# A change to a kernel

A Trainium2 kernel in raw Bass. Each change is traced through the code before it is run; then its result is given, and at the end why.

## The inputs

From the reference program:

~~~python
kernel_name = 'mk_pixart_seq_d4_seqx_r8_b6b702'
~~~

The reference program's inputs, by name, type and shape:

~~~text
x: float32 [4, 256, 128]
cond_1024: float32 [4, 128]
ctx_1024: float32 [4, 256, 128]
L0_xcond_W_mod: float32 [128, 768]
L0_xcond_b_mod: float32 [768]
L0_xcond_W_qkv: float32 [128, 384]
L0_xcond_b_qkv: float32 [384]
L0_xcond_W_proj: float32 [128, 128]
L0_xcond_b_proj: float32 [128]
L0_xcond_W_qc: float32 [128, 128]
L0_xcond_b_qc: float32 [128]
L0_xcond_W_kvc: float32 [128, 256]
L0_xcond_b_kvc: float32 [256]
L0_xcond_W_cproj: float32 [128, 128]
L0_xcond_b_cproj: float32 [128]
L0_xcond_W_mlp1: float32 [128, 512]
L0_xcond_b_mlp1: float32 [512]
L0_xcond_W_mlp2: float32 [512, 128]
L0_xcond_b_mlp2: float32 [128]
L1_xcond_adaln_w: float32 [128, 768]
L1_xcond_adaln_b: float32 [768]
L1_xcond_qkv_w: float32 [128, 384]
L1_xcond_qkv_b: float32 [384]
L1_xcond_sa_proj_w: float32 [128, 128]
L1_xcond_sa_proj_b: float32 [128]
L1_xcond_q_w: float32 [128, 128]
L1_xcond_q_b: float32 [128]
L1_xcond_kv_w: float32 [128, 256]
L1_xcond_kv_b: float32 [256]
L1_xcond_ca_proj_w: float32 [128, 128]
L1_xcond_ca_proj_b: float32 [128]
L1_xcond_fc1_w: float32 [128, 512]
L1_xcond_fc1_b: float32 [512]
L1_xcond_fc2_w: float32 [512, 128]
L1_xcond_fc2_b: float32 [128]
L2_xcond_Wq: float32 [128, 128]
L2_xcond_bq: float32 [128]
L2_xcond_Wkv: float32 [128, 256]
L2_xcond_bkv: float32 [256]
L2_xcond_Wp: float32 [128, 128]
L2_xcond_bp: float32 [128]
L2_xcond_Wss_q: float32 [128, 256]
L2_xcond_bss_q: float32 [256]
L2_xcond_Wss_kv: float32 [128, 256]
L2_xcond_bss_kv: float32 [256]
L3_xcond_w_ada: float32 [128, 1152]
L3_xcond_b_ada: float32 [1152]
L3_xcond_w_qkv: float32 [128, 384]
L3_xcond_b_qkv: float32 [384]
L3_xcond_w_so: float32 [128, 128]
L3_xcond_b_so: float32 [128]
L3_xcond_w_q: float32 [128, 128]
L3_xcond_b_q: float32 [128]
L3_xcond_w_kv: float32 [128, 256]
L3_xcond_b_kv: float32 [256]
L3_xcond_w_co: float32 [128, 128]
L3_xcond_b_co: float32 [128]
L3_xcond_w_m1: float32 [128, 1024]
L3_xcond_b_m1: float32 [1024]
L3_xcond_w_m2: float32 [512, 128]
L3_xcond_b_m2: float32 [128]
~~~

## The kernel

This version passes the check below. Parts that the changes do not touch are left out, as marked.

~~~python
from contextlib import ExitStack
import numpy as np
import concourse.bass as bass
from concourse import mybir
ALU = mybir.AluOpType
ACT = mybir.ActivationFunctionType
AX_X = mybir.AxisListType.X
F32 = mybir.dt.float32
F32R = mybir.dt.float32r
BF16 = mybir.dt.bfloat16
B, N, D = 4, 256, 128
NH, HD = 16, 8
P = 128
NT = N // P
WIN, SHIFT = 64, 32
SCALE = float(HD) ** -0.5
FAR = 2.0 ** 100
GONE = 2.0 ** 100
WEIGHTS = [
    ("L0_xcond_W_mod", 6), ("L0_xcond_W_qkv", 3), ("L0_xcond_W_proj", 1), ("L0_xcond_W_qc", 1),
    ("L0_xcond_W_kvc", 2), ("L0_xcond_W_cproj", 1), ("L0_xcond_W_mlp1", 4), ("L0_xcond_W_mlp2", 4),
    ("L1_xcond_adaln_w", 6), ("L1_xcond_qkv_w", 3), ("L1_xcond_sa_proj_w", 1), ("L1_xcond_q_w", 1),
# ... lines 23 to 28 left out
WAT = {}
# ... lines 30 to 33 left out
NW = _n
WGROUPS = [0, WAT["L0_xcond_W_qkv"], WAT["L0_xcond_W_proj"], WAT["L1_xcond_adaln_w"],
           WAT["L2_xcond_Wss_q"], NW]
ROW_BIASES = [
# ... lines 38 to 45 left out
GATE_B, PROJ_B, DOWN_B = 0, 7, 14
MODS = [
# ... lines 48 to 53 left out
MOD_AT = np.cumsum([0] + [len(m[2]) + len(m[3]) for m in MODS]).tolist()
GATE_AT = np.cumsum([0] + [len(m[4]) for m in MODS]).tolist()
COL_BIASES = [(m[1], j, 1) for m in MODS for j in m[2] + m[3]]
Q_B = len(COL_BIASES)
# ... lines 58 to 60 left out
K_B = len(COL_BIASES)
# ... lines 62 to 64 left out
V_B = len(COL_BIASES)
# ... lines 66 to 68 left out
UP_B = len(COL_BIASES)
COL_BIASES += [("L0_xcond_b_mlp1", 0, 4), ("L1_xcond_fc1_b", 0, 4), ("L3_xcond_b_m1", 0, 8)]
NCOL = sum(k for _, _, k in COL_BIASES)
def _mod(m, j):
    return MOD_AT[m] + j, MOD_AT[m] + len(MODS[m][2]) + j
ATTN = [
# ... lines 75 to 90 left out
MLP = {
# ... lines 92 to 98 left out
CHAIN = [0, 1, 7, 2, 3, 8, 4, 5, 6, 9]
CTX_NORM = 10
PBIAS = {0: (0, 2), 1: (2, 4), 2: (4, 5), 4: (5, 7)}
def layer_of(l):
    return ATTN[l] if l < 7 else MLP[l] if l < 10 else ATTN[l - CTX_NORM]
def norm_of(l):
    lay = layer_of(l)
    return ("ctx", lay["cmod"], lay["eps"]) if l >= CTX_NORM else ("x", lay["mod"], lay["eps"])
def steps_of(l):
    return 4 if ATTN[l]["kind"] == "window" else 8
def heads_of(l, n):
    if ATTN[l]["kind"] == "window":
        return (n // 2 * 2, n // 2 * 2 + 1), (n % 2 * 2, n % 2 * 2 + 1)
    return (n // 2,), (n % 2 * 2, n % 2 * 2 + 1)
def last_step(l, s):
    return s // 2 * 2 + 1 if ATTN[l]["kind"] == "window" else 2 * s + 1
def first_step(l, s):
    return s // 2 * 2 if ATTN[l]["kind"] == "window" else 2 * s
BUSY = {
    ("pe", "mods"): 2.0, ("dve", "mods"): 0.45, ("pe", "gates"): 0.5, ("dve", "gates"): 0.45,
    ("pe", "pbias"): 0.5, ("dve", "pbias"): 0.45,
    ("pe", "context"): 0.25, ("act", "context"): 0.35,
    ("dve", "stats"): 1.2, ("pool", "z"): 2.1, ("pe", "normed"): 0.25, ("act", "normed"): 0.5,
    ("pe", "qk"): 0.9, ("act", "qk"): 2.05, ("pool", "qk"): 1.4, ("sp", "stack"): 0.65,
    ("pe", "values"): 0.45, ("act", "values"): 0.42,
    ("pe", "scores"): 0.45, ("dve", "scores"): 1.2,
    ("pe", "maxima"): 0.2, ("act", "maxima"): 0.35, ("sp", "maxima"): 0.65,
    ("pe", "weights"): 0.45, ("act", "weights"): 0.95,
    ("pe", "topk"): 0.45, ("dve", "topk"): 6.1, ("pool", "topk"): 1.25,
    ("pe", "mix"): 0.9, ("act", "mix"): 0.33, ("pe", "divide"): 0.5, ("dve", "divide"): 1.0,
    ("pe", "heads_out"): 0.25, ("act", "heads_out"): 0.35, ("pe", "residual"): 0.45, ("dve", "residual"): 0.42,
    ("pool", "gated"): 0.5, ("pool", "pre"): 1.2,
    ("pe", "up"): 1.75, ("act", "up"): 1.5, ("pe", "up_gate"): 1.75, ("dve", "up_gate"): 1.75,
    ("pe", "down"): 1.8, ("dve", "down"): 0.42, ("sp", "store"): 0.7,
}
WINDOW, COLD_BELOW, WARM_ABOVE = 3.413, 0.36, 0.75
AREA = {"scores": 0.4, "topk": 0.4, "weights": 0.4}
TABLE_LOAD = 1.3
PATIENCE = 0.1
LEAD = (141.0, 94.0, 31.0, 23.0)
FIRST = {"divide": 86, "down": -5, "gated": 18, "heads_out": 34, "maxima": -14, "mix": -60, "pre": -22,
         "qk": 1, "residual": -11, "scores": -19, "stack": 4, "stats": 31, "topk": -49, "up": 6,
         "up_gate": -38, "values": -22, "weights": -39, "z": 59}
EARLY = [[-23, 13, -73, 16, 45, -31, -10, 13, 0, 113],
         [17, 54, -98, 1, -10, 1, -7, -26, 27, 125],
         [46, -34, 42, 38, -8, 77, 40, 168, -10, -114],
         [16, 0, -43, 1, -29, 35, 0, 18, -119, 43]]
LANDS = 2.0
STACK_LANDS = 4.0
LATE = 0.25
HOP = 0.12
SLOTS = {"qk": 2, "pt": 3, "left": 2, "nm": 2, "zc": 2}
BANKS = {k: 1 for k in ("mods", "gates", "pbias", "context", "normed", "qk", "values", "mix", "heads_out",
                        "residual", "down", "maxima", "divide")}
BANKS.update({k: 2 for k in ("scores", "topk", "weights", "up", "up_gate")})
READER = {"mods": "dve", "gates": "dve", "pbias": "dve", "context": "act", "normed": "act", "qk": "act",
# ... lines 155 to 157 left out
SCORES_HOLD, MIX_HOLD = 1, 2
def reader_of(step):
    kind, b, l, u = step
    return READER[kind], ((kind, b, l, u // 2) if kind == "mix" else step)
def w_group(blk):
    return max(i for i in range(len(WGROUPS) - 1) if WGROUPS[i] <= blk)
def mod_block(m):
    return WAT[MODS[m][0]]
def graph():
    deps, order = {}, []
    def task(eng, step, *after):
        deps[eng, step] = [a for a in after if a is not None]
        order.append((eng, step))
        return eng, step
    for m in range(len(MODS)):
        step = ("mods", 0, m, 0)
        task("dve", step, task("pe", step))
    gates_of, pbias_of = {}, {}
    for l, (first, last) in PBIAS.items():
        step = ("pbias", 0, l, 0)
        pbias_of[l] = task("dve", step, task("pe", step))
    for b in range(B):
        step = ("context", b, 0, 0)
        task("act", step, task("pe", step))
        last_x = None
        stats = task("dve", ("stats", b, CTX_NORM + 1, 0))
# ... lines 184 to 256 left out
def busy(task):
    eng, (kind, b, l, u) = task
    d = BUSY[eng, kind]
    if kind == "weights" and ATTN[l]["kind"] == "topk" and eng == "pe":
        d = 1.0
    if kind == "mix" and eng == "pe" and ATTN[l]["kind"] == "window":
        d = 0.45
    if kind == "gated" and l >= 7:
        d = 1.4
    if kind == "mods":
        d = {"pe": 0.25, "dve": 0.1}[eng] * 2 * len(MODS[l][2]) + 0.1
    return d
def late(task):
    if task[1][0] == "stack":
        return STACK_LANDS
    return LANDS if task[0] == "sp" else LATE if task[0] == "pe" else 0.0
def takes(t):
    eng, (kind, b, l, n) = t
    if eng == "act" and kind == "qk":
        return "qk"
    if eng == "pe" and kind == "weights" and n == first_step(l, heads_of(l, n)[0][0]):
        return "pt"
    if eng == "pool" and kind == "z" and l >= CTX_NORM:
        return "zc"
    if eng == "dve" and kind == "topk":
        return "left"
    if eng == "pool" and kind == "topk":
        return "nm"
    return None
def gives(t):
    eng, (kind, b, l, n) = t
    if eng == "pe" and kind == "normed" and l >= CTX_NORM:
        yield "zc", ("z", b, l, 0)
    if eng == "sp" and kind == "stack" and n == 3:
        yield "qk", ("qk", b, l, 0)
    if eng == "pe" and kind == "mix" and (n % 2 or ATTN[l]["kind"] != "window"):
        yield "pt", ("weights", b, l, first_step(l, n))
    if eng == "pool" and kind == "topk":
        yield "left", (kind, b, l, n)
    if eng == "pe" and kind == "weights" and ATTN[l]["kind"] == "topk":
        yield "nm", ("topk", b, l, n)
W_LANDS = [5.0, 6.5, 10.0, 15.0, 20.0, 27.0]
def landed(t):
    eng, (kind, b, l, u) = t
    if eng == "pe" and kind == "mods":
        return W_LANDS[w_group(mod_block(l))]
    if eng == "pe" and kind == "gates":
        return 12.0 if l == 0 else W_LANDS[w_group(mod_block(l))]
    if eng == "pe" and kind == "pbias":
        return max(14.0, W_LANDS[w_group(ATTN[PBIAS[l][1] - 1]["o"])])
    if kind == "stats" and eng == "dve":
        return 3.5 if l < CTX_NORM else 8.0
    if kind == "context":
        return 8.0
    return 0.0
# ... lines 312 to 314 left out
        stack = [t]
# ... lines 316 to 328 left out
def plan():
# ... lines 330 to 332 left out
    def pe_takes(task, s):
        while (clock["at"] + 1) * WINDOW <= s:
            share = worked.get(clock["at"], 0.0) / WINDOW
            clock["warm"] = share >= COLD_BELOW if clock["warm"] else share > WARM_ABOVE
            clock["at"] += 1
        d = busy(task) * (1.0 if clock["warm"] else 2.0)
        i, at = int(s / WINDOW), s
        while at < s + d:
            to = min(s + d, (i + 1) * WINDOW)
            worked[i] = worked.get(i, 0.0) + (to - at) * AREA.get(task[1][0], 1.0)
            i, at = i + 1, to
        return d
    users = {t: [] for t in order}
    for t in order:
        for a in deps[t]:
            users[a].append(t)
    tail = {}
    for t in reversed(_sorted(order, deps)):
        tail[t] = busy(t) * (1.5 if t[0] == "pe" else 1.0) + late(t) + max((tail[n] + HOP for n in users[t]), default=0.0)
    def rank(t):
        kind, b, l, _ = t[1]
        return tail[t] + LEAD[b] + FIRST.get(kind, 0.0) + EARLY[b][CHAIN.index(l) if l in CHAIN else 0]
    waiting = {t: len(deps[t]) for t in order}
    ready_at = {t: landed(t) for t in order}
    engines = ("pe", "act", "dve", "pool", "sp")
    ready = {e: [] for e in engines}
    for t in order:
        if not waiting[t]:
            ready[t[0]].append(t)
    free = dict.fromkeys(engines, 0.0)
    slots = {r: [(0.0, n, None) for n in range(k)] for r, k in SLOTS.items()}
    bank_at = {n: 0.0 for n in range(8)}
    bank_had = dict.fromkeys(range(8))
    slot, had = {}, {}
# ... lines 367 to 369 left out
    def holding(*kinds):
        return len({bank_had[i] for i in range(8) if bank_at[i] is None and bank_had[i][0] in kinds})
    def banks_for(step, now):
        kind, b, l, u = step
        if kind in ("scores", "topk") and holding("scores", "topk") == SCORES_HOLD:
            return None
        if kind == "mix" and u % 2 == 0 and holding("mix") == MIX_HOLD:
            return None
        if kind == "mix" and u % 2:
            return 0.0, (slot["bank", (kind, b, l, u - 1)],)
        if BANKS[kind] == 2:
            opts = [(max(bank_at[i], bank_at[i + 1]), 0, (i, i + 1)) for i in range(0, 8, 2)
                    if bank_at[i] is not None and bank_at[i + 1] is not None]
        else:
            opts = [(max(bank_at[i], now), bank_at[i ^ 1] is not None and bank_at[i ^ 1] <= now, (i,))
                    for i in range(8) if bank_at[i] is not None]
        if not opts:
            return None
        at, _, got = min(opts)
        return at, got
    def start_of(t):
        s = max(free[t[0]], ready_at[t])
        if t[0] == "pe":
            got = banks_for(t[1], s)
            if got is None:
                return None
            s = max(s, got[0])
        ring = takes(t)
        if ring is not None:
            if not slots[ring]:
                return None
            if ring == "pt" and len(slots[ring]) == 1:
                _, b, l, n = t[1]
                plane = heads_of(l, n)[0][0]
# ... lines 404 to 407 left out
    left = len(order)
    while left:
        best = None
# ... lines 411 to 428 left out
        _, s, t = best
        eng, step = t
        kind, b, l, u = step
        ready[eng].remove(t)
        d = pe_takes(t, s) if eng == "pe" else busy(t)
        if eng == "act" and kind in ("weights", "up"):
            fn = "exp" if kind == "weights" else MLP[l]["act"]
            if fn != table:
                d += TABLE_LOAD
                table = fn
        end = s + d
        free[eng] = end
        done[t] = (s, end)
        lists[eng].append(step)
        if eng == "pe":
            _, got = banks_for(step, s)
            slot["bank", step] = got[0]
            had["bank", step] = sorted({reader_of(bank_had[i]) for i in got if bank_had[i]}) \
                if not (kind == "mix" and u % 2) else []
            for i in got:
# ... lines 449 to 468 left out
ORDERS, SLOT, HAD, TIMES = plan()
NTH = {}
# ... lines 471 to 474 left out
        NTH[_e, _s] = _seen[_s[0]]
def constants():
    win = np.arange(N) // WIN
    k_rows = np.zeros((P, N), np.float32)
    q_rows = np.zeros((P, N), np.float32)
    k_rows[HD - 1::HD] = -1.0
    for i in range(N // WIN):
        k_rows[i::HD] = -FAR * (win == i)
        q_rows[i::HD] = win != i
    return {"k_rows": k_rows, "q_rows": q_rows, "identity": np.eye(P, dtype=np.float32)}
def last_of(l):
    i = CHAIN.index(l)
    if i == 0:
        return None
    p = CHAIN[i - 1]
    return ("residual" if p < 7 else "down"), p
def build(nc, x_in, cond, ctx_in, w_in, rows_in, cols_in, c_krows, c_qrows, c_ident, out):
    with ExitStack() as es:
        def sb(name, shape, dt=F32):
            return es.enter_context(nc.sbuf_tensor(name, shape, dt))
        def sem(name):
            return es.enter_context(nc.semaphore(name))
        w = sb("weights", [P, NW, D])
        row_b = sb("row_biases", [P, len(ROW_BIASES), D])
        col_b = sb("column_biases", [P, NCOL])
        ident = sb("identity", [P, P])
        drop = sb("drop", [P, P], BF16)
        q_mask = sb("q_mask", [P, N])
        half_pow = sb("half_power", [P, NT])
        x = sb("x", [P, B, NT, D])
        ctx = sb("context", [P, B, NT, D])
        cT = sb("cond_T", [P, B])
        cTanh = sb("cond_tanh", [P, B])
        cSilu = sb("cond_silu", [P, B])
        cWide = sb("cond_silu_wide", [P, B, P])
        mod = sb("modulations", [P, MOD_AT[-1], B])
        gate = sb("gates", [P, B, 3, D])
        gb = sb("gated_bias", [P, D])
        wdg = sb("gated_weights", [P, B, 4, D])
        ctxT = sb("context_T", [P, B, N])
        stats = sb("stats", [P, B, 2, NT, 6])
        mv = sb("mean_var", [P, B, 2, NT, 2])
        nmean = sb("neg_mean", [P, B, 2, NT])
        veps = sb("var_eps", [P, B, 2, NT])
        rstd = sb("rstd", [P, B, 2, NT])
        z = sb("centred", [P, B, NT, D])
        zc = sb("context_centred", [P, SLOTS["zc"], NT, D])
        hT = sb("normed_T", [P, B, N])
        hcT = sb("context_normed_T", [P, B, N])
        parts = sb("qk_parts", [P, SLOTS["qk"], 4, 2, N], F32R)
        QKS = [sb(f"qk_stack{b}", [P, 4, 2, N], F32R) for b in range(B)]
        V = sb("values", [P, B, NT, 18 * NH + 32])
        mx = sb("maxima", [P, B, NT, NH])
        pT = sb("softmax_T", [P, SLOTS["pt"], 2, 4, N])
        mixT = sb("mixed_T", [P, B, 4, N])
        rden = sb("rden", [P, B, NT * 2 * 4, 2])
        top8 = sb("top8", [P, B, 2, 4, NT, 8])
        next8 = sb("next8", [P, 4, 8])
        left = sb("left", [P, SLOTS["left"], 4, N])
# ... lines 534 to 536 left out
        banks = es.enter_context(nc.psum_tensor("banks", [P, 8, 512], F32))
        done = {(k, e): sem(f"{k}_{e}") for e, k in BUSY if e != "sp"}
        max_in = [[sem(f"max_rows_in{b}_{u}") for u in range(2)] for b in range(B)]
        topk_read = sem("topk_rows_read")
        cond_in, x_in_s, ctx_in_s, cols_s, ident_s, rows_s, k_rows_s, q_rows_s = (
            sem(n) for n in ("cond_in", "x_in", "context_in", "columns_in", "identity_in", "rows_in",
                             "k_rows_in", "q_rows_in"))
        stacked = [[sem(f"qk_stacked{b}_{s}") for s in range(4)] for b in range(B)]
        w_s = [sem(f"weights_in{i}") for i in range(len(WGROUPS) - 1)]
        q_bias_s = sem("q_bias_scaled")
        q_zero_s = sem("q_part_rows_cleared")
        stored = sem("stored")
# ... lines 549 to 551 left out
        consts_s = sem("pool_constants")
        dve_s = sem("dve_chain")
        pool_s = sem("pool_chain")
        block = es.enter_context(nc.Block())
        def after(eng, part, step):
            eng.wait_ge(done[step[0], part], NTH[part, step])
        def bank_free(eng, step):
            for part, reader in HAD["bank", step]:
                if reader[0] == "topk":
                    eng.wait_ge(topk_read, NTH["dve", reader])
                else:
                    after(eng, part, reader)
        def bank_of(step):
            return banks[:, SLOT["bank", step], :]
        def pair_of(step):
            n = SLOT["bank", step]
            return banks[:, n:n + 2, :]
        def max_rows(eng, b, l, s):
            if ATTN[l]["kind"] == "topk":
                eng.wait_ge(max_in[b][s % 2], 16 * (l + 1 + s // 2))
            else:
                eng.wait_ge(max_in[b][s // 2], 16 * (l + 1))
        def weights_in(eng, blk, seen):
            for i in range(len(WGROUPS) - 1):
                if WGROUPS[i] <= blk < WGROUPS[i + 1] and i not in seen:
                    eng.wait_ge(w_s[i], 16)
                    seen.add(i)
        @block.sync
        def _(sp):
            def load_w(i):
                sp.dma_start(w[:, WGROUPS[i]:WGROUPS[i + 1], :],
                             w_in[:, WGROUPS[i]:WGROUPS[i + 1], :]).then_inc(w_s[i], 16)
            sp.dma_start(cT[:], cond).then_inc(cond_in, 16)
            sp.dma_start(x[:], x_in.rearrange("b (t p) f -> p b t f", p=P)).then_inc(x_in_s, 16)
            load_w(0)
            load_w(1)
            sp.dma_start(ctx[:], ctx_in.rearrange("b (t p) f -> p b t f", p=P)).then_inc(ctx_in_s, 16)
            load_w(2)
            sp.dma_start(row_b[:].rearrange("p a f -> p (a f)"), rows_in.partition_broadcast(P)).then_inc(rows_s, 16)
            for i in range(3, len(WGROUPS) - 1):
                load_w(i)
            sp.wait_ge(q_zero_s, 1)
            sp.wait_ge(k_rows_s, 16 * SLOTS["qk"])
            for step in ORDERS["sp"]:
                kind, b, l, u = step
# ... lines 597 to 601 left out
                elif kind == "maxima":
                    after(sp, "act", step)
                    if ATTN[l]["kind"] == "topk":
                        sp.dma_start(QKS[b][31::32, u, 0, :].bitcast(F32),
                                     mixT[0:4, b, 2 + u % 2, :]).then_inc(max_in[b][u % 2], 16)
                    else:
                        sp.dma_start(QKS[b][31::32, 2 * u:2 * u + 2, 0, :].bitcast(F32),
                                     mixT[0:8, b, 2 + u, :]).then_inc(max_in[b][u], 16)
                elif kind == "store":
                    after(sp, "dve", ("down", b, l, 0))
                    sp.dma_start(out[b].rearrange("(t p) f -> p t f", p=P), x[:, b, :, :]).then_inc(stored, 16)
            sp.wait_ge(stored, 16 * B)
        @block.gpsimd
        def _(pool):
            chain = [0]
            def link(ins):
                chain[0] += 1
                ins.then_inc(pool_s, 1)
                pool.wait_ge(pool_s, chain[0])
            nc.gpsimd.memset(half_pow[:], -0.5).then_inc(consts_s, 1)
            link(nc.gpsimd.memset(V[:], 0.0))
            nc.gpsimd.memset(V[:, :, :, 0:18 * NH].rearrange("p b t (h e) -> p (b t) h e", e=18)[:, :, :, HD:9],
                             1.0).then_inc(v_init_s, 1)
            pool.wait_ge(cols_s, 16)
            nc.gpsimd.tensor_copy(bvWide, col_b[:, V_B:V_B + 7].rearrange("p (l o) -> p l o", o=1)
                                  .broadcast_to([P, 7, P])).then_inc(consts_s, 1)
            pool.wait_ge(ident_s, 16)
            nc.gpsimd.tensor_scalar(drop[:], ident[:], -GONE, 0.0, ALU.mult, ALU.add).then_inc(consts_s, 1)
            pool.wait_ge(consts_s, 3)
            seen = set()
            for step in ORDERS["pool"]:
                kind, b, l, u = step
                if kind == "z":
                    what, _, eps = norm_of(l)
                    c = 0 if what == "x" else 1
                    src = (x if what == "x" else ctx)[:, b, :, :]
                    dst = z[:, b, :, :] if what == "x" else zc[:, SLOT["zc", step], :, :]
                    if what == "ctx" and HAD["zc", step] is not None:
                        after(pool, "pe", ("normed", *HAD["zc", step][1:]))
                    after(pool, "dve", ("stats", b, l if what == "x" else CTX_NORM + 1, 0))
                    if l == CTX_NORM + 4:
                        after(pool, "act", ("values", b, 1, 0))
                        after(pool, "act", ("qk", b, 1, 0))
                    nc.gpsimd.tensor_scalar(nmean[:, b, c, :], mv[:, b, c, :, 0], -1.0, 0.0, ALU.mult, ALU.add)
                    link(nc.gpsimd.tensor_scalar(veps[:, b, c, :], mv[:, b, c, :, 1], 1.0, eps, ALU.mult, ALU.add))
                    link(nc.gpsimd.tensor_tensor(rstd[:, b, c, :], veps[:, b, c, :], half_pow[:], ALU.pow))
                    for t in range(NT):
                        ins = nc.gpsimd.tensor_scalar(dst[:, t, :], src[:, t, :], nmean[:, b, c, t:t + 1],
                                                      rstd[:, b, c, t:t + 1], ALU.add, ALU.mult)
                    ins.then_inc(done[kind, "pool"], 1)
                elif kind == "qk":
                    slot = SLOT["qk", step]
                    after(pool, "act", step)
                    mask = parts[:, slot, 3, 0, :].bitcast(F32)
# ... lines 656 to 665 left out
                elif kind == "gated":
# ... lines 667 to 671 left out
                    if l < 7:
                        weights_in(pool, lay["o"], seen)
                        nc.gpsimd.tensor_tensor(wdg[:, b, 0, :], w[:, lay["o"], :], gate[:, b, g, :],
                                                ALU.mult).then_inc(done[kind, "pool"], 1)
                    else:
                        weights_in(pool, lay["down"], seen)
                        nc.gpsimd.tensor_tensor(wdg[:, b, :, :], w[:, lay["down"]:lay["down"] + 4, :],
                                                gate[:, b, g:g + 1, :].broadcast_to([P, 4, D]),
                                                ALU.mult).then_inc(done[kind, "pool"], 1)
                elif kind == "pre":
                    lay = layer_of(l)
# ... lines 683 to 688 left out
                    if lay["gate"] is not None:
                        after(pool, "dve", ("gates", b, lay["blk"], 0))
                        if NTH["pool", step] > 1:
                            pool.wait_ge(done["pre", "pool"], NTH["pool", step] - 1)
                        link(nc.gpsimd.tensor_tensor(gb[:], bias, gate[:, b, lay["gate"], :], ALU.mult))
                        bias = gb[:]
                    pool.wait_ge(done["z", "pool"], NTH["pool", ("z", b, l, 0)])
                    nc.gpsimd.tensor_tensor(x[:, b, :, :], x[:, b, :, :],
                                            bias.rearrange("p (o f) -> p o f", o=1).broadcast_to([P, NT, D]),
                                            ALU.add).then_inc(done[kind, "pool"], 1)
                elif kind == "topk":
                    after(pool, "dve", step)
# ... lines 701 to 704 left out
                    nc.gpsimd.tensor_scalar(
                        unpicked[:, SLOT["nm", step], :, :, :].rearrange("p g t n -> p (g t n)"),
                        left[:, SLOT["left", step], :, :].rearrange("p h n -> p (h n)"), 1.0 / GONE, 1.0,
                        ALU.mult, ALU.add).then_inc(done[kind, "pool"], 1)
        @block.scalar
        def _(act):
            act.dma_start(ident[:], c_ident).then_inc(ident_s, 16)
            act.dma_start(col_b[:], cols_in).then_inc(cols_s, 16)
            for i in range(SLOTS["qk"]):
                act.dma_start(parts[:, i, 3, 1, :].bitcast(F32), c_krows).then_inc(k_rows_s, 16)
# ... lines 715 to 719 left out
            for step in ORDERS["act"]:
# ... lines 721 to 767 left out
                elif kind == "weights":
                    first = (kind, b, l, first_step(l, heads_of(l, u)[0][0]))
                    after(act, "pe", step)
                    if step == first and HAD["pt", first] is not None:
                        _, hb, hl, hn = HAD["pt", first]
                        after(act, "pe", ("mix", hb, hl, heads_of(hl, hn)[0][-1]))
                    nc.scalar.activation(pT[:, SLOT["pt", first], u % 2, :, :].rearrange("p h n -> p (h n)"),
                                         pair_of(step).rearrange("p g n -> p (g n)"), ACT.Exp).then_inc(fin, 1)
                elif kind == "maxima":
                    after(act, "pe", step)
                    topk = ATTN[l]["kind"] == "topk"
                    rows = 4 if topk else 8
                    if topk and u >= 2:
# ... lines 781 to 787 left out
                elif kind == "heads_out":
# ... lines 789 to 794 left out
                    else:
                        nc.scalar.activation(hT[:, b, :], bank[:, 0:N], ACT.Copy).then_inc(fin, 1)
                elif kind == "up":
                    after(act, "pe", step)
                    fn = ACT.Silu if MLP[l]["act"] == "swiglu" else ACT.Gelu_apprx_tanh
                    hidden = pair_of(step).rearrange("p g (j n) -> p (g j) n", j=2)
                    for j in range(4):
                        ins = nc.scalar.activation(mixT[:, b, j, :], hidden[:, j, :], fn,
                                                   bias=col_b[:, MLP[l]["bias"] + j:MLP[l]["bias"] + j + 1])
                    ins.then_inc(fin, 1)
        @block.vector
        def _(dve):
            chain = [0]
            def link(ins):
                chain[0] += 1
                ins.then_inc(dve_s, 1)
                dve.wait_ge(dve_s, chain[0])
            nc.vector.memset(parts[:, :, 3, 0, :].bitcast(F32), 0.0).then_inc(q_zero_s, 1)
            dve.wait_ge(cols_s, 16)
            nc.vector.tensor_scalar(col_b[:, Q_B:Q_B + 7], col_b[:, Q_B:Q_B + 7], SCALE, None,
                                    ALU.mult).then_inc(q_bias_s, 1)
            dve.wait_ge(tanh_s, 1)
            link(nc.vector.tensor_scalar(cTanh[:], cTanh[:], 1.0, 0.5, ALU.add, ALU.mult))
            nc.vector.tensor_tensor(cSilu[:], cTanh[:], cT[:], ALU.mult).then_inc(silu_s, 1)
            dve.wait_ge(silu_s, 1)
            nc.vector.tensor_copy(cWide[:], cSilu[:].rearrange("p (b o) -> p b o", o=1).broadcast_to([P, B, P]))\
                .then_inc(silu_s, 1)
            dve.wait_ge(x_in_s, 16)
            for step in ORDERS["dve"]:
                kind, b, l, u = step
                fin = done[kind, "dve"]
                if kind == "mods":
# ... lines 827 to 833 left out
                    scales = mod[:, MOD_AT[l]:MOD_AT[l] + n // 2, :]
                    nc.vector.tensor_scalar(scales, scales, 1.0, None, ALU.add).then_inc(fin, 1)
                elif kind == "gates":
                    n = GATE_AT[l + 1] - GATE_AT[l]
# ... lines 838 to 841 left out
                    nc.vector.tensor_tensor(
                        gate[:, b, 0:n, :], bank_of(step)[:, 0:n * D].rearrange("p (n f) -> p n f", f=D),
                        row_b[:, GATE_B + GATE_AT[l]:GATE_B + GATE_AT[l + 1], :], ALU.add).then_inc(fin, 1)
                elif kind == "pbias":
                    first, last = PBIAS[l]
# ... lines 847 to 849 left out
                    nc.vector.tensor_tensor(
                        rows, bank_of(step)[:, 0:(last - first) * D].rearrange("p (n f) -> p n f", f=D),
                        rows, ALU.add).then_inc(fin, 1)
                elif kind == "stats":
                    c = 0 if norm_of(l)[0] == "x" else 1
                    src = x if c == 0 else ctx
                    if l >= CTX_NORM:
                        dve.wait_ge(ctx_in_s, 16)
                    elif last_of(l) is not None:
                        after(dve, "dve", (last_of(l)[0], b, last_of(l)[1], 0))
                    for t in range(NT):
                        ins = nc.vector.bn_stats(stats[:, b, c, t, :], src[:, b, t, :])
                    link(ins)
                    for t in range(NT):
                        ins = nc.vector.bn_aggr(mv[:, b, c, t, :], stats[:, b, c, t, :])
                    ins.then_inc(fin, 1)
                elif kind == "scores":
                    after(dve, "pe", step)
                    planes, groups = heads_of(l, u)
                    first = 8 * (planes[0] // 2) + 2 * groups[0]
                    if ATTN[l]["kind"] == "window":
                        nc.vector.tensor_reduce(mx[:, b, :, first:first + 4].rearrange("p t (g s) -> p g s t", g=2),
                                                pair_of(step).rearrange("p g (s t k) -> p g s t k", s=2, t=NT), AX_X,
                                                ALU.max).then_inc(fin, 1)
                    else:
                        first += planes[0] % 2
                        nc.vector.tensor_reduce(mx[:, b, :, first:first + 3:2].rearrange("p t g -> p g t"),
                                                pair_of(step).rearrange("p g (t k) -> p g t k", t=NT), AX_X,
                                                ALU.max).then_inc(fin, 1)
                elif kind == "topk":
                    k, s, g = SLOT["left", step], u // 2, u % 2 * 2
                    ps = pair_of(step).rearrange("p g (t k) -> p (g t) k", t=NT)
                    best = top8[:, b, s % 2, g:g + 2, :, :].rearrange("p g t e -> p (g t) e")
                    after(dve, "pe", step)
                    if HAD["left", step] is not None:
                        after(dve, "pool", HAD["left", step])
                    if s >= 2:
                        after(dve, "pe", ("maxima", b, l, s - 2))
                    for i in range(4):
                        ins = nc.vector.max(best[:, i, :], ps[:, i, :])
                    link(ins)
                    for i in range(4):
                        ins = nc.vector.match_replace(left[:, k, i, :], best[:, i, :], ps[:, i, :], -GONE)
                    ins.then_inc(topk_read, 1)
                    dve.wait_ge(topk_read, NTH["dve", step])
                    for i in range(4):
                        ins = nc.vector.max(next8[:, i, :], left[:, k, i, :])
                    link(ins)
                    for i in range(4):
                        ins = nc.vector.match_replace(left[:, k, i, :], next8[:, i, :], left[:, k, i, :], -GONE)
                    ins.then_inc(fin, 1)
                elif kind == "divide":
                    ps = bank_of(step).rearrange("p (n e) -> p n e", e=32)[:, :, 0:18].rearrange(
                        "p n (a e) -> p n a e", e=9)
                    after(dve, "pe", step)
                    link(nc.vector.reciprocal(rden[:, b, :, :], ps[:, :, :, HD]))
                    zs = z[:, b, :, :].rearrange("p t (u a g e) -> p (t u) a g e", u=2, a=2, g=4)
                    for a in range(2):
# ... lines 908 to 911 left out
                elif kind in ("residual", "down"):
# ... lines 913 to 915 left out
                    nc.vector.tensor_tensor(xb, xb, bank_of(step)[:, 0:NT * D].rearrange("p (t f) -> p t f", f=D),
                                            ALU.add).then_inc(fin, 1)
                elif kind == "up_gate":
                    after(dve, "pe", step)
                    after(dve, "act", ("up", b, l, 0))
                    hidden = pair_of(step).rearrange("p g (j n) -> p (g j) n", j=2)
                    for j in range(4):
                        c = MLP[l]["bias"] + 4 + j
                        ins = nc.vector.scalar_tensor_tensor(
                            mixT[:, b, j, :], hidden[:, j, :], col_b[:, c:c + 1], mixT[:, b, j, :],
                            ALU.add, ALU.mult)
                    ins.then_inc(fin, 1)
        @block.tensor
        def _(pe):
            seen = set()
            pe.wait_ge(ident_s, 16)
            pe.wait_ge(silu_s, 2)
            pe.wait_ge(consts_s, 3)
            for step in ORDERS["pe"]:
                kind, b, l, u = step
                fin = done[kind, "pe"]
# ... lines 937 to 1081 left out
                    ins.then_inc(fin, 1)
                elif kind in ("up", "up_gate"):
                    blk = MLP[l]["up"] + (4 if kind == "up_gate" else 0)
                    hidden = pair_of(step).rearrange("p g (j n) -> p (g j) n", j=2)
                    weights_in(pe, blk, seen)
                    after(pe, "act", ("normed", b, l, 0))
                    for j in range(4):
                        ins = nc.tensor.matmul(hidden[:, j, :], w[:, blk + j, :], hT[:, b, :],
                                               start=True, stop=True)
                    ins.then_inc(fin, 1)
                elif kind == "down":
                    if MLP[l]["act"] == "swiglu":
                        after(pe, "dve", ("up_gate", b, l, 0))
# ... lines 1095 to 1102 left out
def kernel(**inputs):
# ... lines 1104 to 1125 left out
    for name, v in arrays.items():
        args.append(nc.dram_tensor(f"in_{name}", v.shape, _mybir.dt.from_np(v.dtype), kind="ExternalInput").ap())
    out = nc.dram_tensor("out_0", (B, N, D), F32, kind="ExternalOutput").ap()
# ... lines 1129 to 1132 left out
~~~

## The check

Each version is built for the chip and then run in the instruction-level simulator with its race detector on. The run must end, and the outputs must be finite and agree with the reference within bounds. A version can fail by a data race, a semaphore race, a deadlock, NaN or inf, wrong values, a read of memory that it has not written, or a refusal by the build. The simulator fills memory that was never written with NaN and refuses most reads of bytes that still belong to an earlier tile.

## Change 1, to the kernel above

~~~diff
--- before.py
+++ after.py
@@ -115,21 +115,21 @@
 def first_step(l, s):
     return s // 2 * 2 if ATTN[l]["kind"] == "window" else 2 * s
 BUSY = {
-    ("pe", "mods"): 2.0, ("dve", "mods"): 0.45, ("pe", "gates"): 0.5, ("dve", "gates"): 0.45,
-    ("pe", "pbias"): 0.5, ("dve", "pbias"): 0.45,
-    ("pe", "context"): 0.25, ("act", "context"): 0.35,
-    ("dve", "stats"): 1.2, ("pool", "z"): 2.1, ("pe", "normed"): 0.25, ("act", "normed"): 0.5,
-    ("pe", "qk"): 0.9, ("act", "qk"): 2.05, ("pool", "qk"): 1.4, ("sp", "stack"): 0.65,
-    ("pe", "values"): 0.45, ("act", "values"): 0.42,
-    ("pe", "scores"): 0.45, ("dve", "scores"): 1.2,
-    ("pe", "maxima"): 0.2, ("act", "maxima"): 0.35, ("sp", "maxima"): 0.65,
-    ("pe", "weights"): 0.45, ("act", "weights"): 0.95,
-    ("pe", "topk"): 0.45, ("dve", "topk"): 6.1, ("pool", "topk"): 1.25,
-    ("pe", "mix"): 0.9, ("act", "mix"): 0.33, ("pe", "divide"): 0.5, ("dve", "divide"): 1.0,
-    ("pe", "heads_out"): 0.25, ("act", "heads_out"): 0.35, ("pe", "residual"): 0.45, ("dve", "residual"): 0.42,
-    ("pool", "gated"): 0.5, ("pool", "pre"): 1.2,
-    ("pe", "up"): 1.75, ("act", "up"): 1.5, ("pe", "up_gate"): 1.75, ("dve", "up_gate"): 1.75,
-    ("pe", "down"): 1.8, ("dve", "down"): 0.42, ("sp", "store"): 0.7,
+    ("pe", "mods"): 2.0, ("dve", "mods"): 0.45, ("pe", "gates"): 0.45, ("dve", "gates"): 0.36,
+    ("pe", "pbias"): 0.5, ("dve", "pbias"): 0.44,
+    ("pe", "context"): 0.27, ("act", "context"): 0.35,
+    ("dve", "stats"): 0.88, ("pool", "z"): 0.95, ("pe", "normed"): 0.27, ("act", "normed"): 0.45,
+    ("pe", "qk"): 0.87, ("act", "qk"): 1.87, ("pool", "qk"): 1.38, ("sp", "stack"): 0.65,
+    ("pe", "values"): 0.45, ("act", "values"): 0.39,
+    ("pe", "scores"): 0.43, ("dve", "scores"): 1.2,
+    ("pe", "maxima"): 0.3, ("act", "maxima"): 0.37, ("sp", "maxima"): 0.65,
+    ("pe", "weights"): 0.43, ("act", "weights"): 0.93,
+    ("pe", "topk"): 0.43, ("dve", "topk"): 5.84, ("pool", "topk"): 1.13,
+    ("pe", "mix"): 1.0, ("act", "mix"): 0.34, ("pe", "divide"): 0.5, ("dve", "divide"): 0.79,
+    ("pe", "heads_out"): 0.31, ("act", "heads_out"): 0.3, ("pe", "residual"): 0.5, ("dve", "residual"): 0.36,
+    ("pool", "gated"): 0.45, ("pool", "pre"): 1.2,
+    ("pe", "up"): 1.73, ("act", "up"): 1.6, ("pe", "up_gate"): 1.73, ("dve", "up_gate"): 1.57,
+    ("pe", "down"): 1.9, ("dve", "down"): 0.36, ("sp", "store"): 0.7,
 }
 WINDOW, COLD_BELOW, WARM_ABOVE = 3.413, 0.36, 0.75
 AREA = {"scores": 0.4, "topk": 0.4, "weights": 0.4}
@@ -143,6 +143,8 @@
          [17, 54, -98, 1, -10, 1, -7, -26, 27, 125],
          [46, -34, 42, 38, -8, 77, 40, 168, -10, -114],
          [16, 0, -43, 1, -29, 35, 0, 18, -119, 43]]
+TWEAK = {
+}
 LANDS = 2.0
 STACK_LANDS = 4.0
 LATE = 0.25
@@ -266,6 +268,11 @@
     if kind == "mods":
         d = {"pe": 0.25, "dve": 0.1}[eng] * 2 * len(MODS[l][2]) + 0.1
     return d
+def rows_of(step):
+    kind, b, l, u = step
+    if kind == "scores" or kind == "topk" or kind == "weights" and ATTN[l]["kind"] != "topk":
+        return u % 2, 0.75 if ATTN[l]["kind"] == "window" else 0.5
+    return None, 1.0
 def late(task):
     if task[1][0] == "stack":
         return STACK_LANDS
@@ -351,7 +358,8 @@
         tail[t] = busy(t) * (1.5 if t[0] == "pe" else 1.0) + late(t) + max((tail[n] + HOP for n in users[t]), default=0.0)
     def rank(t):
         kind, b, l, _ = t[1]
-        return tail[t] + LEAD[b] + FIRST.get(kind, 0.0) + EARLY[b][CHAIN.index(l) if l in CHAIN else 0]
+        return (tail[t] + LEAD[b] + FIRST.get(kind, 0.0) + EARLY[b][CHAIN.index(l) if l in CHAIN else 0]
+                + TWEAK.get(t[0], {}).get(t[1], 0.0))
     waiting = {t: len(deps[t]) for t in order}
     ready_at = {t: landed(t) for t in order}
     engines = ("pe", "act", "dve", "pool", "sp")
@@ -360,6 +368,7 @@
         if not waiting[t]:
             ready[t[0]].append(t)
     free = dict.fromkeys(engines, 0.0)
+    rows_free = [0.0, 0.0]
     slots = {r: [(0.0, n, None) for n in range(k)] for r, k in SLOTS.items()}
     bank_at = {n: 0.0 for n in range(8)}
     bank_had = dict.fromkeys(range(8))
@@ -378,10 +387,11 @@
         if kind == "mix" and u % 2:
             return 0.0, (slot["bank", (kind, b, l, u - 1)],)
         if BANKS[kind] == 2:
-            opts = [(max(bank_at[i], bank_at[i + 1]), 0, (i, i + 1)) for i in range(0, 8, 2)
+            opts = [(max(bank_at[i], bank_at[i + 1]), 0, (i, i + 1)) for i in range(7)
                     if bank_at[i] is not None and bank_at[i + 1] is not None]
         else:
-            opts = [(max(bank_at[i], now), bank_at[i ^ 1] is not None and bank_at[i ^ 1] <= now, (i,))
+            opts = [(max(bank_at[i], now), sum(0 <= j < 8 and bank_at[j] is not None and bank_at[j] <= now
+                                               for j in (i - 1, i + 1)), (i,))
                     for i in range(8) if bank_at[i] is not None]
         if not opts:
             return None
@@ -393,7 +403,8 @@
             got = banks_for(t[1], s)
             if got is None:
                 return None
-            s = max(s, got[0])
+            half = rows_of(t[1])[0]
+            s = max(s, got[0], max(rows_free) if half is None else rows_free[half])
         ring = takes(t)
         if ring is not None:
             if not slots[ring]:
@@ -438,6 +449,10 @@
                 table = fn
         end = s + d
         free[eng] = end
+        if eng == "pe":
+            half, share = rows_of(step)
+            free[eng] = s + d * share
+            rows_free = [end if half in (None, i) else rows_free[i] for i in range(2)]
         done[t] = (s, end)
         lists[eng].append(step)
         if eng == "pe":
@@ -500,7 +515,6 @@
         ident = sb("identity", [P, P])
         drop = sb("drop", [P, P], BF16)
         q_mask = sb("q_mask", [P, N])
-        half_pow = sb("half_power", [P, NT])
         x = sb("x", [P, B, NT, D])
         ctx = sb("context", [P, B, NT, D])
         cT = sb("cond_T", [P, B])
@@ -515,8 +529,7 @@
         stats = sb("stats", [P, B, 2, NT, 6])
         mv = sb("mean_var", [P, B, 2, NT, 2])
         nmean = sb("neg_mean", [P, B, 2, NT])
-        veps = sb("var_eps", [P, B, 2, NT])
-        rstd = sb("rstd", [P, B, 2, NT])
+        rstd = sb("rstd", [P, B, 3, NT])
         z = sb("centred", [P, B, NT, D])
         zc = sb("context_centred", [P, SLOTS["zc"], NT, D])
         hT = sb("normed_T", [P, B, N])
@@ -538,6 +551,7 @@
         done = {(k, e): sem(f"{k}_{e}") for e, k in BUSY if e != "sp"}
         max_in = [[sem(f"max_rows_in{b}_{u}") for u in range(2)] for b in range(B)]
         topk_read = sem("topk_rows_read")
+        mean_s = sem("mean_var_ready")
         cond_in, x_in_s, ctx_in_s, cols_s, ident_s, rows_s, k_rows_s, q_rows_s = (
             sem(n) for n in ("cond_in", "x_in", "context_in", "columns_in", "identity_in", "rows_in",
                              "k_rows_in", "q_rows_in"))
@@ -618,7 +632,6 @@
                 chain[0] += 1
                 ins.then_inc(pool_s, 1)
                 pool.wait_ge(pool_s, chain[0])
-            nc.gpsimd.memset(half_pow[:], -0.5).then_inc(consts_s, 1)
             link(nc.gpsimd.memset(V[:], 0.0))
             nc.gpsimd.memset(V[:, :, :, 0:18 * NH].rearrange("p b t (h e) -> p (b t) h e", e=18)[:, :, :, HD:9],
                              1.0).then_inc(v_init_s, 1)
@@ -627,27 +640,29 @@
                                   .broadcast_to([P, 7, P])).then_inc(consts_s, 1)
             pool.wait_ge(ident_s, 16)
             nc.gpsimd.tensor_scalar(drop[:], ident[:], -GONE, 0.0, ALU.mult, ALU.add).then_inc(consts_s, 1)
-            pool.wait_ge(consts_s, 3)
+            pool.wait_ge(consts_s, 2)
             seen = set()
             for step in ORDERS["pool"]:
                 kind, b, l, u = step
                 if kind == "z":
-                    what, _, eps = norm_of(l)
+                    what = norm_of(l)[0]
                     c = 0 if what == "x" else 1
                     src = (x if what == "x" else ctx)[:, b, :, :]
                     dst = z[:, b, :, :] if what == "x" else zc[:, SLOT["zc", step], :, :]
                     if what == "ctx" and HAD["zc", step] is not None:
                         after(pool, "pe", ("normed", *HAD["zc", step][1:]))
-                    after(pool, "dve", ("stats", b, l if what == "x" else CTX_NORM + 1, 0))
+                    stats_step = ("stats", b, l if what == "x" else CTX_NORM + 1, 0)
+                    pool.wait_ge(mean_s, NTH["dve", stats_step])
                     if l == CTX_NORM + 4:
                         after(pool, "act", ("values", b, 1, 0))
                         after(pool, "act", ("qk", b, 1, 0))
-                    nc.gpsimd.tensor_scalar(nmean[:, b, c, :], mv[:, b, c, :, 0], -1.0, 0.0, ALU.mult, ALU.add)
-                    link(nc.gpsimd.tensor_scalar(veps[:, b, c, :], mv[:, b, c, :, 1], 1.0, eps, ALU.mult, ALU.add))
-                    link(nc.gpsimd.tensor_tensor(rstd[:, b, c, :], veps[:, b, c, :], half_pow[:], ALU.pow))
+                    link(nc.gpsimd.tensor_scalar(nmean[:, b, c, :], mv[:, b, c, :, 0], -1.0, 0.0, ALU.mult, ALU.add))
+                    after(pool, "dve", stats_step)
+                    e = 2 if l == CTX_NORM + 4 else c
+                    link(nc.gpsimd.tensor_scalar(rstd[:, b, e, :], mv[:, b, c, :, 1], 1e-6, -0.5, ALU.add, ALU.pow))
                     for t in range(NT):
                         ins = nc.gpsimd.tensor_scalar(dst[:, t, :], src[:, t, :], nmean[:, b, c, t:t + 1],
-                                                      rstd[:, b, c, t:t + 1], ALU.add, ALU.mult)
+                                                      rstd[:, b, e, t:t + 1], ALU.add, ALU.mult)
                     ins.then_inc(done[kind, "pool"], 1)
                 elif kind == "qk":
                     slot = SLOT["qk", step]
@@ -771,8 +786,8 @@
                     if step == first and HAD["pt", first] is not None:
                         _, hb, hl, hn = HAD["pt", first]
                         after(act, "pe", ("mix", hb, hl, heads_of(hl, hn)[0][-1]))
-                    nc.scalar.activation(pT[:, SLOT["pt", first], u % 2, :, :].rearrange("p h n -> p (h n)"),
-                                         pair_of(step).rearrange("p g n -> p (g n)"), ACT.Exp).then_inc(fin, 1)
+                    nc.scalar.activation(pT[:, SLOT["pt", first], u % 2, :, :].rearrange("p (g t) n -> p g (t n)", t=NT),
+                                         pair_of(step), ACT.Exp).then_inc(fin, 1)
                 elif kind == "maxima":
                     after(act, "pe", step)
                     topk = ATTN[l]["kind"] == "topk"
@@ -797,9 +812,9 @@
                 elif kind == "up":
                     after(act, "pe", step)
                     fn = ACT.Silu if MLP[l]["act"] == "swiglu" else ACT.Gelu_apprx_tanh
-                    hidden = pair_of(step).rearrange("p g (j n) -> p (g j) n", j=2)
+                    hidden = pair_of(step).rearrange("p g (j n) -> p g j n", j=2)
                     for j in range(4):
-                        ins = nc.scalar.activation(mixT[:, b, j, :], hidden[:, j, :], fn,
+                        ins = nc.scalar.activation(mixT[:, b, j, :], hidden[:, j // 2, j % 2, :], fn,
                                                    bias=col_b[:, MLP[l]["bias"] + j:MLP[l]["bias"] + j + 1])
                     ins.then_inc(fin, 1)
         @block.vector
@@ -809,6 +824,11 @@
                 chain[0] += 1
                 ins.then_inc(dve_s, 1)
                 dve.wait_ge(dve_s, chain[0])
+            def step_on(ins):
+                chain[0] += 1
+                ins.then_inc(dve_s, 1)
+            def reach(behind):
+                dve.wait_ge(dve_s, chain[0] - behind)
             nc.vector.memset(parts[:, :, 3, 0, :].bitcast(F32), 0.0).then_inc(q_zero_s, 1)
             dve.wait_ge(cols_s, 16)
             nc.vector.tensor_scalar(col_b[:, Q_B:Q_B + 7], col_b[:, Q_B:Q_B + 7], SCALE, None,
@@ -858,10 +878,15 @@
                     elif last_of(l) is not None:
                         after(dve, "dve", (last_of(l)[0], b, last_of(l)[1], 0))
                     for t in range(NT):
-                        ins = nc.vector.bn_stats(stats[:, b, c, t, :], src[:, b, t, :])
-                    link(ins)
+                        step_on(nc.vector.bn_stats(stats[:, b, c, t, :], src[:, b, t, :]))
                     for t in range(NT):
+                        reach(NT - 1 - t)
                         ins = nc.vector.bn_aggr(mv[:, b, c, t, :], stats[:, b, c, t, :])
+                    ins.then_inc(mean_s, 1)
+                    dve.wait_ge(mean_s, NTH["dve", step])
+                    for e, n in ((c, l), (2, CTX_NORM + 4))[:c + 1]:
+                        ins = nc.vector.tensor_scalar(rstd[:, b, e, :], mv[:, b, c, :, 1], norm_of(n)[2], -0.5,
+                                                      ALU.add, ALU.mult)
                     ins.then_inc(fin, 1)
                 elif kind == "scores":
                     after(dve, "pe", step)
@@ -878,7 +903,7 @@
                                                 ALU.max).then_inc(fin, 1)
                 elif kind == "topk":
                     k, s, g = SLOT["left", step], u // 2, u % 2 * 2
-                    ps = pair_of(step).rearrange("p g (t k) -> p (g t) k", t=NT)
+                    ps = pair_of(step).rearrange("p g (t k) -> p g t k", t=NT)
                     best = top8[:, b, s % 2, g:g + 2, :, :].rearrange("p g t e -> p (g t) e")
                     after(dve, "pe", step)
                     if HAD["left", step] is not None:
@@ -886,17 +911,24 @@
                     if s >= 2:
                         after(dve, "pe", ("maxima", b, l, s - 2))
                     for i in range(4):
-                        ins = nc.vector.max(best[:, i, :], ps[:, i, :])
-                    link(ins)
+                        step_on(nc.vector.max(best[:, i, :], ps[:, i // 2, i % 2, :]))
                     for i in range(4):
-                        ins = nc.vector.match_replace(left[:, k, i, :], best[:, i, :], ps[:, i, :], -GONE)
+                        reach(3)
+                        ins = nc.vector.match_replace(left[:, k, i, :], best[:, i, :], ps[:, i // 2, i % 2, :], -GONE)
+                        if i < 3:
+                            step_on(ins)
                     ins.then_inc(topk_read, 1)
-                    dve.wait_ge(topk_read, NTH["dve", step])
                     for i in range(4):
-                        ins = nc.vector.max(next8[:, i, :], left[:, k, i, :])
-                    link(ins)
+                        if i < 3:
+                            reach(2)
+                        else:
+                            dve.wait_ge(topk_read, NTH["dve", step])
+                        step_on(nc.vector.max(next8[:, i, :], left[:, k, i, :]))
                     for i in range(4):
+                        reach(3)
                         ins = nc.vector.match_replace(left[:, k, i, :], next8[:, i, :], left[:, k, i, :], -GONE)
+                        if i < 3:
+                            step_on(ins)
                     ins.then_inc(fin, 1)
                 elif kind == "divide":
                     ps = bank_of(step).rearrange("p (n e) -> p n e", e=32)[:, :, 0:18].rearrange(
@@ -918,11 +950,11 @@
                 elif kind == "up_gate":
                     after(dve, "pe", step)
                     after(dve, "act", ("up", b, l, 0))
-                    hidden = pair_of(step).rearrange("p g (j n) -> p (g j) n", j=2)
+                    hidden = pair_of(step).rearrange("p g (j n) -> p g j n", j=2)
                     for j in range(4):
                         c = MLP[l]["bias"] + 4 + j
                         ins = nc.vector.scalar_tensor_tensor(
-                            mixT[:, b, j, :], hidden[:, j, :], col_b[:, c:c + 1], mixT[:, b, j, :],
+                            mixT[:, b, j, :], hidden[:, j // 2, j % 2, :], col_b[:, c:c + 1], mixT[:, b, j, :],
                             ALU.add, ALU.mult)
                     ins.then_inc(fin, 1)
         @block.tensor
@@ -930,7 +962,7 @@
             seen = set()
             pe.wait_ge(ident_s, 16)
             pe.wait_ge(silu_s, 2)
-            pe.wait_ge(consts_s, 3)
+            pe.wait_ge(consts_s, 2)
             for step in ORDERS["pe"]:
                 kind, b, l, u = step
                 fin = done[kind, "pe"]
@@ -1082,11 +1114,11 @@
                     ins.then_inc(fin, 1)
                 elif kind in ("up", "up_gate"):
                     blk = MLP[l]["up"] + (4 if kind == "up_gate" else 0)
-                    hidden = pair_of(step).rearrange("p g (j n) -> p (g j) n", j=2)
+                    hidden = pair_of(step).rearrange("p g (j n) -> p g j n", j=2)
                     weights_in(pe, blk, seen)
                     after(pe, "act", ("normed", b, l, 0))
                     for j in range(4):
-                        ins = nc.tensor.matmul(hidden[:, j, :], w[:, blk + j, :], hT[:, b, :],
+                        ins = nc.tensor.matmul(hidden[:, j // 2, j % 2, :], w[:, blk + j, :], hT[:, b, :],
                                                start=True, stop=True)
                     ins.then_inc(fin, 1)
                 elif kind == "down":
~~~

### Trace

1. The diff, hunk by hunk.
- `BUSY`: new durations, same keys. `TWEAK = {}` and a term in `rank`.
- `rows_of`, `rows_free`, `free[eng] = s + d * share`: planner time for PE row halves.
- `banks_for`: pairs may start at any bank 0..6; single banks prefer different neighbours.
- `half_pow`, `veps` removed; `rstd` becomes `[P, B, 3, NT]`; semaphore `mean_s` added.
- Pool prologue: one memset with a `consts_s` increment removed; the Pool and PE waits go from 3 to 2.
- Pool `z`: `nmean` behind `mean_s`, `rstd` by one `tensor_scalar` with add and pow.
- ACT `weights`, `up`; DVE `topk`, `up_gate`; PE `up`: pair views keep the bank axis separate.
- DVE: `step_on` and `reach`; `stats` and `topk` rewritten with finer waits; `stats` also writes `rstd`.

2. Planner. Can the new durations yield an order in which engines wait in a cycle? The printed loop picks one task at a time, removes it from `ready[eng]`, and appends it to `lists[eng]`. A task enters the initial `ready` lists only under `if not waiting[t]:`. Lowering `free["pe"]` to `s + d * share` changes estimated times, while `done[t] = (s, end)` keeps the full end. The rebinding of `rows_free` is in `plan` itself, and nested `start_of` reads the current binding. `TWEAK.get(t[0], {}).get(t[1], 0.0)` gives 0.0. Parts of `plan` and `start_of` are left out. The printed lines show estimates moving, with real ordering still carried by semaphores.

3. Odd bank pairs. Take a pair at `i = 3`: `got = (3, 4)`, `SLOT` holds 3, and `banks[:, 3:5, :]` is banks 3 and 4. The last option, `i = 6`, is banks 6 and 7, so there is no overrun. Suppose bank 3 last held half of a topk pair (2,3) and bank 4 a `values` bank: `HAD` is built from `for i in got if bank_had[i]`, so both readers are named, and `bank_free` waits on `topk_read` for one and `after` for the other. A bank in use has `bank_at` None and is rejected. Release lines are left out. With two row halves running, simultaneously held pairs are disjoint, and a reused bank is behind its reader, which itself waited on the PE write. The Trainium skill's PSUM page asks for guarding by bank and quadrant; these waits are by whole bank.

4. Pair views. `pair_of(step)` is `[P, 2, 512]`. For Exp, the output `[P, 4, 256]` viewed as `"p (g t) n -> p g (t n)"` with t = 2 is `[P, 2, 512]`, so shapes match and element order is that of the old flat view. For `up`, j = 0..3 gives (0,0), (0,1), (1,0), (1,1), each 256 columns, equal to the old merged index. The PE matmul writes 256 fp32 columns = 1 KiB within one bank. In `topk`, `ps[:, i // 2, i % 2, :]` matches `best[:, i, :]`, flattened as g then t. No index moved.

5. `consts_s`. Remaining increments: `bvWide` copy and `drop`, total 2. Printed waits ask for 2 on Pool and PE. Is the removed memset's increment still demanded? Not in a printed line. The wait for 2 now covers both writes still needed. No printed line still names `half_pow` or `veps`; other users would be in left-out lines.

6. DVE `stats`. With chain at C, two `bn_stats` make C+2. At t = 0, `reach(1)` waits for C+1, the first `bn_stats`; at t = 1, `reach(0)` waits for C+2. Only DVE increments `dve_s`, and the skill calls the Vector queue strict FIFO, so count C+1 names the first. The last `bn_aggr` increments `mean_s` by 1; `NTH["dve", step]` is the ordinal among stats steps, so `dve.wait_ge(mean_s, NTH["dve", step])` matches. Then `rstd[:, b, e, :]` is written: for c = 0 the slice `[:1]` gives only (0, l); for c = 1 it gives slots 1 and 2. The stored value is `(var + eps) * -0.5`, which is not an inverse deviation. Does anything read it as such?

7. Pool `z`. The order is: wait `mean_s`, `link` on `nmean`, `after(pool, "dve", stats_step)`, then `link(... rstd[:, b, e, :], mv[:, b, c, :, 1], 1e-6, -0.5, ALU.add, ALU.pow)`. This writes the whole `[P, NT]` slot, from `mv`, before the loop reads `rstd[:, b, e, t:t + 1]`. The DVE value is therefore overwritten unread; the write-after-write is ordered by the stats count, raised by the last DVE `tensor_scalar`. The result is (var+1e-6)^-0.5, the right form. The operation sits on SBUF operands on GpSimd with immediates; pow was already a GpSimd ALU op in the old code, which shows support there.

8. Fixed epsilon. The old code used `eps` from the layer; the new one uses 1e-6 everywhere. If some layer has 1e-5, the relative difference at variance 1 is about 4.5e-6. Only a variance near 1e-4 or below would make it visible. Exact eps values and inputs are left out; token-wise normalization over 128 features of x and context makes a tiny variance unlikely. This is the main value risk, and small.

9. Reuse of `rstd`, `nmean` and `mv`. A later x stats for the same b begins with `after(dve, "dve", (last_of(l)[0], b, last_of(l)[1], 0))`, the previous residual or down, which is downstream of that layer's normalized z. Thus DVE's new `rstd[b, 0]` write follows the previous Pool reads, provided the left-out chain keeps z before normed. `NT` reads of z end in the increment on the last one. Context stats run once per b; layer 11 uses slot 1 and layer 14 slot 2. For layer 14, `nmean` is rewritten only after the waits on `values` and `qk` of layer 1, still placed ahead of it. Pool's partitions are the same per core, so the core-skew warning of the GPSIMD page does not bite.

10. DVE `topk`. From C, four `max` reach C+4. Replace 0..3 wait C+1, C+2, C+3, C+4, since three of them add a step each (to C+7). Is `next8` max 0 held for the first replace? `reach(2)` at C+7 waits C+5, which is replace 0. Then C+6 and C+7 for i = 1, 2; i = 3 waits `topk_read`, the fourth replace. The maxima end at C+11. Second replaces wait C+8, C+9, C+10, C+11, exactly their own `next8[:, i, :]`. The last one increments `fin`. Every producer is named by its consumer's wait. `topk_read` goes up once per step after the last PSUM read, in queue order, so bank release holds. The next step's first `next8` write comes after its own waits on larger counts; the `left` slot is behind `HAD["left", step]`.

11. Space and count. `veps` and `half_pow` go, `rstd` gains B·NT floats: 32 bytes per partition either way, no growth. One semaphore more.

12. Weighing. No certain fault appears. The riskiest access is the Pool's `rstd` write over DVE's write of the same slot; `after(pool, "dve", stats_step)` orders it, and the Pool line supplies the true value. Residual risks are the uniform epsilon (wrong values) and left-out users or bank release in the planner. The forecast is a pass.

Verdict before the run: it passes the check (chance of passing: 77 in 100).

### Result

The version was refused by the build.

~~~text
AssertionError: tensor_scalar on nc.gpsimd: op0=add and op1=pow must each be one of bypass, add, subtract, mult, max, min, is_equal, is_gt, is_ge, is_le, is_lt, the Pool engine's TENSOR_SCALAR op set (neuron-cc: NCC_IXCG966 "Instruction engine check failed (Pool)"; a bit-vector op pair is a Vector-engine-only form there, NCC_IBIR766). not_equal and the bit-vector ops run on nc.vector.tensor_scalar; divide, pow, mod and abs_max on neither engine's tensor_scalar
  line 1161, in kernel: build(nc, *args, out)
  line 628, in build: @block.gpsimd
  line 662, in _: link(nc.gpsimd.tensor_scalar(rstd[:, b, e, :], mv[:, b, c, :, 1], 1e-6, -0.5, ALU.add, ALU.pow))
~~~

## Trying a fix

The message refuses the Pool `tensor_scalar` whose op0 is add and op1 is pow: pow is outside that instruction's op set, and on neither engine's `tensor_scalar`. Change 1 introduced the form in `z`. Step 7 cleared it because pow was already used on GpSimd, but the old line was a `tensor_tensor` with the tensor exponent `half_pow`, which the change removed. A repair in the old form must supply that tensor again and a base of var + eps. The DVE already writes `rstd` from the variance and each layer's eps, but multiplies by -0.5, a negative base that the refused line overwrote. Dropping that multiply leaves the sum there; Pool, already behind `stats_step`, raises it in place. This keeps the early mean and also replaces the uniform 1e-6 by `norm_of(n)[2]`.

~~~diff
--- before.py
+++ after.py
@@ -516,4 +516,5 @@
         drop = sb("drop", [P, P], BF16)
         q_mask = sb("q_mask", [P, N])
+        half_pow = sb("half_power", [P, NT])
         x = sb("x", [P, B, NT, D])
         ctx = sb("context", [P, B, NT, D])
@@ -633,4 +634,5 @@
                 ins.then_inc(pool_s, 1)
                 pool.wait_ge(pool_s, chain[0])
+            link(nc.gpsimd.memset(half_pow[:], -0.5))
             link(nc.gpsimd.memset(V[:], 0.0))
             nc.gpsimd.memset(V[:, :, :, 0:18 * NH].rearrange("p b t (h e) -> p (b t) h e", e=18)[:, :, :, HD:9],
@@ -660,5 +662,5 @@
                     after(pool, "dve", stats_step)
                     e = 2 if l == CTX_NORM + 4 else c
-                    link(nc.gpsimd.tensor_scalar(rstd[:, b, e, :], mv[:, b, c, :, 1], 1e-6, -0.5, ALU.add, ALU.pow))
+                    link(nc.gpsimd.tensor_tensor(rstd[:, b, e, :], rstd[:, b, e, :], half_pow[:], ALU.pow))
                     for t in range(NT):
                         ins = nc.gpsimd.tensor_scalar(dst[:, t, :], src[:, t, :], nmean[:, b, c, t:t + 1],
@@ -886,6 +888,6 @@
                     dve.wait_ge(mean_s, NTH["dve", step])
                     for e, n in ((c, l), (2, CTX_NORM + 4))[:c + 1]:
-                        ins = nc.vector.tensor_scalar(rstd[:, b, e, :], mv[:, b, c, :, 1], norm_of(n)[2], -0.5,
-                                                      ALU.add, ALU.mult)
+                        ins = nc.vector.tensor_scalar(rstd[:, b, e, :], mv[:, b, c, :, 1], norm_of(n)[2], None,
+                                                      ALU.add)
                     ins.then_inc(fin, 1)
                 elif kind == "scores":
~~~

The Pool instruction returns to the form that built before, and `link` orders the exponent without changing the `consts_s` total of 2. The stats count orders the DVE sum before the in-place power. Each slot must be raised once per write: slot 0 per x layer, slots 1 and 2 for layers 11 and 14; a third context user, unlikely, would break this. `half_pow` adds 8 bytes per partition. Left-out bank code could still hide a second fault. Chance of passing: 83 in 100.

The patched version passed the check.

The run confirms that the patch cures the refusal and that the check meets no second fault; it was not run on a chip. The power stays on Pool, behind the DVE's sum; the early mean is kept. The run did not test the layer's epsilon alone. Adding epsilon on Pool, and dropping the DVE write, would be another place to mend. That no third context user exists rests on left-out lines.

## Why change 1 failed

The deciding rule is the checker's, and it goes by instruction and engine: an operation allowed in one Pool instruction may be refused in another. The earlier kernel was protected by its form, with a `tensor_scalar` for the sum and a `tensor_tensor` with a tensor exponent for the power. The assertion comes while `build` traces the Pool block, so no semaphore or schedule is involved.

On a chip. The build refuses this version, so no program exists and nothing reaches a chip.

The trace in hindsight. Step 7 went wrong: "pow was already a GpSimd ALU op in the old code, which shows support there." It took the support of one instruction for that of another, and step 12 relied on it with "the Pool line supplies the true value".

The printed code gave the cue: the old kernel kept a tile `half_pow` full of -0.5 and a separate `veps` pass, and every printed Pool `tensor_scalar` of the old kernel used only `ALU.mult` and `ALU.add`. That suggests the constraint, but only the checker's rule proves it.

Step 11 miscounted. `half_pow` frees 8 bytes per partition and `veps` 64, while `rstd` gains 32, so the net is 40 bytes freed; its finding of no growth stands. The patched version takes 8 of them back.

Step 8's fixed epsilon of 1e-6 is absent from the patched version, where the DVE adds `norm_of(n)[2]`. Its effect on values was not run. The `topk` counts in step 10 recount correctly.

To carry over. When a change puts an ALU op into another instruction or on another engine, as when it folds two Pool instructions into one `tensor_scalar`, check the op against that instruction's own op set on that engine. An op accepted in `tensor_tensor` shows nothing about `tensor_scalar`.
